# A change to a kernel

A Trainium2 kernel in raw Bass. Each change is traced through the code before it is run; then its result is given, and at the end why.

## The kernel

This version passes the check below. Parts that the changes do not touch are left out, as marked.

~~~python
from contextlib import ExitStack
import concourse.bass as bass
from concourse import mybir
ALU = mybir.AluOpType
ACT = mybir.ActivationFunctionType
# ... lines 6 to 11 stand in the diff
P = 128
NORM_EPS = 1e-5
LORA_SCALING = 2.0
# ... lines 15 to 22 left out
def lm_tower(nc, x, base, lora_a, lora_b, wq, wk, wv, wo, norm_w, w_gate, w_up, w_down, out):
    B, S = x.shape
    D = base.shape[1]
    R = lora_a.shape[1]
    DH = norm_w.shape[0]
    H = D // DH
    FF = w_gate.shape[0]
    TILES = B * S // P
    CHUNKS = S // P
    KD = D // P
    MF = FF // P
    HG = P // DH
    NG = H // HG
    DV = DH + 1
    SW = HG * DV
    GT = 4
    GW = GT * P
    GROUPS = TILES // GT
    GF = MF * GW
    HALF = GF // 2
    OT = D // P
# ... lines 44 to 49 stand in the diff
            return ctx.enter_context(nc.sbuf_tensor(name, shape, dt))
        def sem(name):
            return ctx.enter_context(nc.semaphore(name))
        big = sb("big", [P, GROUPS * GF])
# ... lines 54 to 59 stand in the diff
        up_lo = sb("up_lo", [P, KD, FF], F16)
        gate_hi = sb("gate_hi", [P, KD, FF], F16)
        gate_lo = sb("gate_lo", [P, KD, FF], F16)
        down_hi = sb("down_hi", [P, MF, D], F16)
        down_lo = sb("down_lo", [P, MF, D], F16)
        absmax = sb("absmax", [P, TILES])
        up_absmax = sb("up_absmax", [P, 2 * GROUPS])
        maxima = sb("maxima", [P, 4])
        top = sb("top", [P, 4])
        pick = sb("pick", [P, 4])
        scales = sb("scales", [P, 32])
        idx = sb("idx", [P, TILES], I32)
        table_loader = sb("table_loader", [P, 1])
        idx_slot = sb("idx_slot", [P, GT], I32)
        stats6 = sb("stats6", [P, 2, 6])
        meanvar = sb("meanvar", [P, 2, 2, 2])
        vareps = sb("vareps", [P, 2, 2])
        rstd = sb("rstd", [P, 2, 2])
        ssq = sb("ssq", [P, H])
        denom2 = sb("denom2", [P, H])
        meansq = sb("meansq", [P, 2, H])
        onorm = sb("onorm", [P, 2, H])
        big_at = [0]
        def in_big(shape):
            n = 1
            for k in shape:
                n *= k
            v = big[:, big_at[0]:big_at[0] + n]
            big_at[0] += n
            assert big_at[0] <= GROUPS * GF
            names = "abcd"[:len(shape)]
            if len(shape) == 1:
                return v
            return v.rearrange(f"p ({' '.join(names)}) -> p {' '.join(names)}",
# ... lines 94 to 101 stand in the diff
        v_ring = in_big([GT, H, DV])
        qkt_ring = in_big([GT, 2 * NG, P])
# ... lines 104 to 110 stand in the diff
        xn2 = in_big([2, D])
        xreg32 = xregion[:].bitcast(F32)
        x_at = [0]
        def in_x(n):
            v = xreg32[:, x_at[0]:x_at[0] + n]
            x_at[0] += n
            assert x_at[0] <= KD * TILES * P
            return v
        wq_t = in_x(KD * D).bitcast(F16).rearrange("p (a k n) -> p a k n", a=2, k=KD)
        wkv_t = in_x(KD * 2 * D).bitcast(F16).rearrange("p (a k n) -> p a k n", a=2, k=KD)
# ... lines 121 to 126 stand in the diff
        quant32 = quant[:].bitcast(F32)
        xn2_t = quant32[:, 0:KD * TILES * P].rearrange("p (k n) -> p k n", k=KD)
        attn_nat = quant32[:, KD * TILES * P:KD * TILES * P + 4 * KD * D].rearrange(
            "p (w k n) -> p w k n", w=4, k=KD)
        x16 = quant[:, 2 * KD * TILES * P:2 * KD * TILES * P + 2 * KD * GW].rearrange(
# ... lines 132 to 134 left out
        idx_rows = big[0:TILES, big_at[0] + 3 * NBLK:big_at[0] + 3 * NBLK + P]
        idx_raw = big[0:TILES, big_at[0] + 3 * NBLK + P:big_at[0] + 3 * NBLK + 2 * P].bitcast(I32)
        xh = xregion[:, 0:KD * TILES * P].rearrange("p (k n) -> p k n", k=KD)
        xl = xregion[:, KD * TILES * P:2 * KD * TILES * P].rearrange("p (k n) -> p k n", k=KD)
        assert KD * FF == HALF
# ... lines 140 to 143 left out
        res = xregion[:, 4 * GF:4 * GF + 4 * GT * D].bitcast(F32).rearrange(
            "p (s t d) -> p s t d", s=2, t=GT)
        o16 = quant[:, 0:2 * GF].rearrange("p (s m n) -> p s m n", s=2, m=MF)
        scores_ps = ctx.enter_context(nc.psum_tensor("scores_ps", [P, HG, 512], F32))
        side_ps = ctx.enter_context(nc.psum_tensor("side_ps", [P, 4, 512], F32))
        kv_bank, qws_bank, lo_bank, turn_bank = (side_ps[:, n, :] for n in range(4))
        banks = [scores_ps[:, n, :] for n in range(HG)] + [kv_bank, qws_bank, lo_bank, turn_bank]
        SET = MF // 2
        assert MF == 6
        def mlp_bank(m):
            return (scores_ps, side_ps)[m // SET][:, m % SET, :]
# ... lines 155 to 160 stand in the diff
        ident_ready = sem("ident_ready")
        consts_ready = sem("consts_ready")
        pool_chain = sem("pool_chain")
# ... lines 164 to 169 stand in the diff
        attn_w_lo = sem("attn_w_lo")
        ffn_w_quantised = sem("ffn_w_quantised")
        ffn_w_turned = sem("ffn_w_turned")
# ... lines 173 to 178 left out
        maxima_turned = sem("maxima_turned")
        pick_ready = sem("pick_ready")
        top_spread = sem("top_spread")
# ... lines 182 to 187 stand in the diff
        h_ready = sem("h_ready")
        stats_done = sem("stats_done")
        meanvar_done = sem("meanvar_done")
# ... lines 191 to 207 left out
        meansq_ready = sem("meansq_ready")
        onorm_ready = sem("onorm_ready")
        o_n_ready = sem("o_n_ready")
# ... lines 211 to 217 stand in the diff
        h2_ready = sem("h2_ready")
        h2_stored = [sem(f"h2_stored{n}") for n in range(GT)]
        stats2_done = sem("stats2_done")
# ... lines 221 to 261 left out
        def fixed(n):
            return isinstance(n, int)
        def at(start, n):
            return slice(start, start + n) if fixed(start) else bass.ds(start, n)
        def due(g, c):
            return not fixed(g) or 0 <= GT * g + c < TILES
        def tile_wait(eng, s, g, c, per=1):
            if not fixed(g):
                eng.wait_ge(s, g * (GT * per) + (c + 1) * per)
            elif GT * g + c >= 0:
                eng.wait_ge(s, min(GT * g + c + 1, TILES) * per)
        def slot_wait(eng, s, g, c, per):
            eng.wait_ge(s, g * per + (c // GT + 1) * per)
        def hold_on_constant(eng):
            eng.wait_ge(consts_ready, 1)
# ... lines 277 to 284 left out
        def half_due(q, c):
            return not fixed(q) or 0 <= SLOTS * q + c < HALVES
        def half_wait(eng, s, q, c):
            if not fixed(q) or SLOTS * q + c >= 0:
                eng.wait_ge(s, q * SLOTS + (c + 1))
        def steps_on_act(q, c):
            return c % 2 == 1 and half_due(q, c) and not (fixed(q) and SLOTS * q + c == HALVES - 1)
# ... lines 292 to 308 left out
        def w_bank(n):
            return banks[n % HG].rearrange("p (k n) -> p k n", k=2)
        def weights_due(i):
            w = -1 if i is None else i - TILES
            return range(3 * w, 3 * w + 3) if 0 <= w < 3 else range(0)
        def attn_w_part(n, low):
            return (wq_t[:, low], wkv_t[:, low, :, 0:D], wkv_t[:, low, :, D:2 * D], wo_t[:, low])[n]
# ... lines 316 to 318 left out
        (S_X, C_X, S_UP, C_UP, S_GATE, C_GATE, S_SILU, C_SILU, S_PROD, C_PROD, S_OUT, UNITS, UNITS_SHARE,
         INVERSE) = (scales[:, n:n + 1] for n in range(14))
        EXP = scales[:, 14:18].bitcast(I32)
# ... lines 322 to 331 stand in the diff
                sp.dma_start(norm_col[r * DH:(r + 1) * DH, :],
                             norm_w.rearrange("(d o) -> d o", o=1)).then_inc(attn_w_loaded, 16)
            for n, w in enumerate((w_up, w_gate, w_down)):
                width = KD * FF
                sp.dma_start(ffn_nat[:, n * width:(n + 1) * width].rearrange("p (k n) -> p k n", n=w.shape[1]),
                             w.rearrange("(k p) n -> p k n", p=P)).then_inc(ffn_w_loaded, 16)
            def iteration(g, u):
                c = u - 3
                if due(g, c):
                    tile_wait(sp, h2_ready, g, c)
                    sp.dma_start(h2_dram[at(g * GT + c, 1)].rearrange("o p d -> p (o d)"),
                                 h_all[:, at(g * GT + c, 1), :].rearrange("p o d -> p (o d)")
                                 ).then_inc(h2_stored[c % GT], 16)
            run_pipeline(sp, iteration)
            for n in range(GT):
                sp.wait_ge(h2_stored[n], 16 * (TILES // GT))
            out_v = out.rearrange("b (c p) d -> b p c d", p=P)
            def load(pair, s):
                sp.dma_start(res[:, s], h2_dram[at(pair * 2 * GT + s * GT, GT)].rearrange("t p d -> p t d")
                             ).then_inc(res_loaded[s], 16)
            def store(pair, s):
                for b in range(B):
                    sp.dma_start(out_v[b, :, at(pair * 4 + s * 2, 2), :],
                                 res[:, s].rearrange("p (c b) d -> p b c d", b=B)[:, b]
                                 ).then_inc(out_stored[s], 16)
            sp.wait_ge(prod_max, 2 * GROUPS)
            load(0, 0)
            load(0, 1)
            def pair_of_groups(q):
                for s in range(2):
                    sp.wait_ge(out_ready, q * (2 * GT) + (s + 1) * GT)
                    store(q, s)
                for s in range(2):
                    sp.wait_ge(out_stored[s], q * 32 + 32)
                    load(q + 1, s)
            with sp.Fori(0, GROUPS // 2 - 1) as q:
                pair_of_groups(q)
            last = GROUPS // 2 - 1
            for s in range(2):
                sp.wait_ge(out_ready, last * 2 * GT + (s + 1) * GT)
                store(last, s)
            for s in range(2):
                sp.wait_ge(out_stored[s], 32 * (GROUPS // 2))
        @block.gpsimd
        def _(pool):
            chain = [0]
            def link(ins):
                chain[0] += 1
                ins.then_inc(pool_chain, 1)
                pool.wait_ge(pool_chain, chain[0])
# ... lines 382 to 387 stand in the diff
            link(pool.affine_select(out=causal.rearrange("p (n t) -> p n t", t=P),
# ... lines 389 to 415 stand in the diff
                    tile_wait(pool, vareps_ready, g, c)
                    if fetch:
                        tile_wait(pool, slot_ready, g, u + GT)
                    pool.tensor_tensor(rstd[:, c % 2, 0:1], vareps[:, c % 2, 0:1], minus_half[:, 0:1],
                                       ALU.pow).then_inc(rstd_ready, 1)
# ... lines 421 to 429 stand in the diff
                    pool.tensor_tensor(onorm[:, c % 2], meansq[:, c % 2], minus_half[:], ALU.pow
                                       ).then_inc(onorm_ready, 1)
                c = u - 3
                if due(g, c):
                    tile_wait(pool, vareps2_ready, g, c)
                    pool.tensor_tensor(rstd[:, c % 2, 1:2], vareps[:, c % 2, 1:2], minus_half[:, 0:1],
# ... lines 436 to 441 stand in the diff
            def copy(dst, src, scale=1.0):
                return act.activation(dst, src, ACT.Copy, scale=scale)
            act.wait_ge(attn_scales_ready, 1)
            for n in range(4):
                copy(attn_w_part(n, 0), attn_w_full(n), TO_F16_ATTN[:, n:n + 1]).then_inc(attn_w_hi, 1)
            act.wait_ge(consts_ready, 1)
            def two_blocks(bank, k=0):
                return bank[:, k * P:(k + KD) * P].rearrange("p (k n) -> p k n", k=KD)
            def iteration(g, u):
                for n in weights_due(GT * g + u - 1 if fixed(g) else None):
                    act.wait_ge(ffn_w_turned, n + 1)
                    copy(w_part(n, 0), w_bank(n)).then_inc(ffn_w_hi, 1)
                c = u
                if due(g, c):
                    tile_wait(act, kv_done, g, c)
                    copy(k_ring[:, c % GT], kv_bank[:, 0:D], FROM_F16_ATTN[:, K:K + 1]).then_inc(k_ready, 1)
                    copy(v_ring[:, c % GT, :, 0:DH], kv_bank[:, D:2 * D].rearrange("p (h d) -> p h d", h=H),
                         FROM_F16_ATTN[:, V:V + 1]).then_inc(v_ready, 1)
                    tile_wait(act, q_done, g, c)
                    copy(qkt_ring[:, c % GT, 0:NG], two_blocks(qws_bank), FROM_F16_ATTN[:, Q:Q + 1]
                         ).then_inc(q_t_ready, 1)
                c = u - 3
                if due(g, c):
                    tile_wait(act, o_turned, g, c)
                    copy(o_t[:, c % 2, 0], two_blocks(turn_bank), NORMED_TO_F16).then_inc(o_hi_ready, 1)
# ... lines 467 to 473 stand in the diff
                    copy(qkt_ring[:, c % GT, NG:2 * NG], two_blocks(kv_bank)).then_inc(k_t_ready, 1)
# ... lines 475 to 482 stand in the diff
                c = u + 1
                if due(g, c):
                    tile_wait(act, xn_turned, g, c)
                    copy(xn_t[:, c % 2, 0], two_blocks(turn_bank), NORMED_TO_F16).then_inc(xn_hi_ready, 1)
                c = u - 4
                if due(g, c):
                    hold_on_constant(act)
                    tile_wait(act, xn2_turned, g, c)
                    copy(xn2_t[:, :, at((g * GT + c) * P, P)], two_blocks(turn_bank, KD)
# ... lines 492 to 494 left out
            def quantise_x(n, s):
                hold_on_constant(act)
                if not fixed(n) or n >= 2:
                    act.wait_ge(xl_ready, n - 1)
                copy(x16[:, s], xn2_t[:, :, at(n * GW, GW)], C_X).then_inc(x16_ready, 1)
                hold_on_constant(act)
                act.wait_ge(x16_ready, n + 1)
                copy(xh[:, :, at(n * GW, GW)], x16[:, s]).then_inc(xh_ready, 1)
            def keep(n, p, at_bank=0, banks_kept=SET):
# ... lines 504 to 506 left out
                copy(big[:, at(n * GF + m * GW, banks_kept * GW)].rearrange("p (m n) -> p m n", n=GW),
# ... lines 508 to 512 left out
            def quantise_first_x():
                copy(x16[:, 0, 0], xn2_t[:, 0, 0:GW], C_X).then_inc(x16_first, 1)
                act.wait_ge(x16_first, 1)
                copy(xh[:, 0, 0:GW], x16[:, 0, 0]).then_inc(xh_first, 1)
                copy(x16[:, 0, 1], xn2_t[:, 1, 0:GW], C_X).then_inc(x16_ready, 1)
                act.wait_ge(x16_ready, 1)
                copy(xh[:, 1, 0:GW], x16[:, 0, 1]).then_inc(xh_ready, 1)
            quantise_first_x()
            for n in range(GT):
                act.wait_ge(h2_stored[n], 16 * (TILES // GT))
# ... lines 523 to 535 left out
            def gate_integers(q, c):
                if half_due(q, c):
                    hold_on_constant(act)
                    copy(half_of(quant, q, c), half_of(big, q, c), C_GATE).then_inc(gate_quantised, 1)
            def gate_half(q, s):
# ... lines 541 to 543 left out
                if half_due(q, c):
                    hold_on_constant(act)
                    half_wait(act, sig_ready, q, c)
                    copy(half_of(big_steps, q, c), half_of(big, q, c), SIG_STEPS).then_inc(steps_ready, 1)
# ... lines 548 to 563 left out
            def silu_half(q, c):
                hold_on_constant(act)
                copy(half_of(quant, q, c), half_of(big, q, c), C_SILU).then_inc(silu_quantised, 1)
# ... lines 567 to 576 left out
            def first_product_half():
                for m in range(SET):
                    whole = m == SET - 1
                    copy(o16[:, 0, m], big[:, m * GW:(m + 1) * GW], C_PROD).then_inc(
                        o16_ready if whole else o16_first, 1)
                    act.wait_ge(o16_ready if whole else o16_first, 1 if whole else m + 1)
                    copy(oh[:, 0, m], o16[:, 0, m]).then_inc(oh_ready if whole else oh_first, 1)
            def product_parts(q, s):
                for half in range(2):
# ... lines 586 to 592 left out
                    copy(o16[:, s, ms].rearrange("p m n -> p (m n)"),
                         big[:, at((q * SLOTS + c) * HALF, HALF)], C_PROD).then_inc(o16_ready, 1)
                    if half == 0 and (not fixed(q) or q >= 1):
                        act.wait_ge(down_done, q * (2 * GT) + (s - 1) * GT)
                    half_wait(act, o16_ready, q, c)
                    copy(oh[:, s, ms], o16[:, s, ms]).then_inc(oh_ready, 1)
# ... lines 599 to 603 left out
        def _(dve):
            chain = [0]
            def link(ins):
                chain[0] += 1
                ins.then_inc(dve_chain, 1)
                dve.wait_ge(dve_chain, chain[0])
            barriers = [0]
            def pick_largest(n, bank):
# ... lines 612 to 614 left out
                if n > 1:
                    link(find)
                    find = dve.tensor_scalar(pick[0:n, 0:n], ident[0:n, 0:n], top[0:n, 0:1], None, ALU.mult)
                find.then_inc(pick_ready, 1)
            def units_of(one, two):
                link(dve.tensor_scalar(UNITS, one, two, None, ALU.mult))
                link(dve.tensor_scalar(UNITS_SHARE, UNITS, 1.0 / QMAX_ACT, None, ALU.mult))
            def largest_per_row(values, s, n):
                dve.wait_ge(s, n)
                dve.tensor_reduce(maxima[:, 0:1], values, AX.X, ALU.max).then_inc(maxima_ready, 1)
            def scale_from_top(scale, inverse):
                dve.wait_ge(top_spread, barriers[0])
                link(dve.tensor_scalar(scale, turn_bank[:, 0:1], UNITS_SHARE, MIN_SCALE, ALU.mult, ALU.max))
                link(dve.reciprocal(INVERSE, scale))
                dve.tensor_scalar(inverse, INVERSE, UNITS, None, ALU.mult).then_inc(scale_ready, 1)
            def scale_of(values, s, n, scale, inverse):
# ... lines 631 to 644 stand in the diff
                              ).then_inc(wo_normed_ready, 1)
            dve.wait_ge(wo_normed_ready, 1)
            dve.tensor_reduce(maxima[:, 3:4], wo_normed, AX.XY, ALU.max, apply_absolute_value=True
                              ).then_inc(maxima_ready, 1)
            pick_largest(4, turn_bank)
            def powers_of_two(largest, least, to, back, back_also, read):
# ... lines 651 to 654 left out
                link(dve.tensor_scalar(exp, to.bitcast(I32), 0x7F800000, None, ALU.bitwise_and))
                link(dve.tensor_scalar(back, exp.bitcast(F32), 2.0**-14 * back_also, None, ALU.mult))
                link(dve.tensor_scalar(exp, to.bitcast(I32), 23, 0xFF, ALU.logical_shift_right,
                                       ALU.bitwise_xor))
                link(dve.tensor_scalar(exp, exp, 23, None, ALU.logical_shift_left))
                return dve.tensor_scalar(to, exp.bitcast(F32), 2.0**13, None, ALU.mult)
            dve.wait_ge(top_spread, 1)
            powers_of_two(turn_bank[:, 0:4], 1e-30, TO_F16_ATTN, FROM_F16_ATTN, 1.0 / NORMED_TO_F16,
                          attn_maxima_read).then_inc(attn_scales_ready, 1)
            for n in range(4):
                dve.wait_ge(attn_w_hi, n + 1)
                dve.scalar_tensor_tensor(out=attn_w_part(n, 1), in0=attn_w_full(n), scalar=TO_F16_ATTN[:, n:n + 1],
                                         in1=attn_w_part(n, 0), op0=ALU.mult, op1=ALU.subtract
# ... lines 668 to 670 left out
            def of(w, values):
                return values[:, w * NBLK // 3:(w + 1) * NBLK // 3]
# ... lines 673 to 678 left out
            def last_maxima():
                link(block_maxima(2))
# ... lines 681 to 683 left out
                link(dve.tensor_scalar(step, step, 1.0 / QMAX_W, MIN_SCALE, ALU.mult, ALU.max))
                link(dve.reciprocal(rstep, step))
# ... lines 686 to 689 left out
            def matrix_scales():
                dve.wait_ge(top_spread, 2)
                link(powers_of_two(spare_scores[:, 0:3], MIN_SCALE * QMAX_W, TO_F16, FROM_F16, 1.0,
                                   ffn_maxima_read))
                for w in range(3):
                    last = dve.tensor_scalar(of(w, fstep), of(w, step), TO_F16[:, w:w + 1], None, ALU.mult)
                link(last)
            def times_step(w, s):
                return dve.tensor_tensor(of(w, blocks), of(w, blocks),
                                         of(w, s).unsqueeze(2).to_broadcast([P, NBLK // 3, QBLOCK]), ALU.mult)
            def rounded(w):
                link(times_step(w, rstep))
# ... lines 702 to 709 stand in the diff
                dve.bn_stats(stats6[:, which], h_all[:, at(g * GT + c, 1), :].rearrange("p o d -> p (o d)")
                             ).then_inc(done, 1)
            def norm_stats(g, c, which, sums, first, second):
# ... lines 713 to 718 left out
            def normed(g, c, which, dst, ready, done):
                tile_wait(dve, ready, g, c)
                dve.tensor_scalar(dst[:, c % 2:c % 2 + 1], h_all[:, at(g * GT + c, 1), :],
                                  meanvar[:, c % 2, which, 0:1], rstd[:, c % 2, which:which + 1],
                                  ALU.subtract, ALU.mult).then_inc(done, 1)
            def low_part(parts, c, ready):
                dve.scalar_tensor_tensor(out=parts[:, c % 2, 1], in0=turn_bank[:, 0:KD * P].rearrange(
                    "p (k n) -> p k n", k=KD), scalar=NORMED_TO_F16, in1=parts[:, c % 2, 0],
                    op0=ALU.mult, op1=ALU.subtract).then_inc(ready, 1)
            o_bank = lo_bank[:, 0:H * DV].rearrange("p (h d) -> p h d", h=H)
            def low_weights(i):
                for n in weights_due(i):
                    dve.wait_ge(ffn_w_hi, n + 1)
                    dve.tensor_tensor(w_part(n, 1), w_bank(n), w_part(n, 0), ALU.subtract).then_inc(ffn_w_lo, 1)
            def iteration(g, u):
                i = GT * g + u if fixed(g) else None
                if i != TILES + 3:
                    low_weights(None if i is None else i - 1)
                c = u - 3
                if due(g, c):
                    tile_wait(dve, onorm_ready, g, c)
                    dve.tensor_tensor(o_n[:, c % 2].rearrange("p (h d) -> p h d", h=H), o_bank[:, :, 0:DH],
                                      onorm[:, c % 2].unsqueeze(2).to_broadcast([P, H, DH]), ALU.mult
                                      ).then_inc(o_n_ready, 1)
                c = u - 4
                if due(g, c):
                    normed(g, c, 1, xn2, rstd2_ready, xn2_ready)
                c = u + 1
                if due(g, c):
                    slot_wait(dve, gathered[c % GT], g, c, 32)
                    tile_wait(dve, lora_done, g, c)
                    dve.tensor_tensor(h_all[:, at(g * GT + c, 1), :], base_ring[:, c % GT:c % GT + 1, :],
                                      lo_bank[:, 0:D].unsqueeze(1), ALU.add).then_inc(h_ready, 1)
                c = u - 3
                if due(g, c):
                    tile_wait(dve, o_hi_ready, g, c)
                    tile_wait(dve, lora_t_ready, g, u + 2)
# ... lines 756 to 760 left out
                if due(g, c):
                    hold_on_constant(dve)
                    tile_wait(dve, xn2_t_ready, g, c)
                    dve.tensor_reduce(absmax[:, at(g * GT + c, 1)], xn2_t[:, :, at((g * GT + c) * P, P)],
# ... lines 765 to 768 left out
                def mask_scores(half):
                    r = slice(2 * half, 2 * half + 2)
                    dve.tensor_tensor(probs[:, (u - 1) % 2, r].rearrange("p r n t -> p r (n t)"),
                                      scores_ps[:, r, 0:NG * P], causal.rearrange("p (r n) -> p r n", r=2),
                                      ALU.mult).then_inc(probs_ready, 1)
# ... lines 774 to 783 left out
                if i == TILES + 1:
                    rounded(2)
                elif i in (TILES - 1, TILES, TILES + 2):
                    times_step(min(i - (TILES - 1), 2), fstep).then_inc(ffn_w_quantised, 1)
                c = u - 2
                if due(g, c):
                    tile_wait(dve, squares_ready, g, c)
                    dve.tensor_scalar(denom2[:].unsqueeze(2), squares[:, c % 2, :, DH:DV], 1.0, NORM_EPS,
                                      ALU.max, ALU.mult).then_inc(denom2_done, 1)
                    dve.tensor_reduce(ssq[:], squares[:, c % 2, :, 0:DH], AX.X, ALU.add).then_inc(ssq_done, 1)
                    tile_wait(dve, ssq_done, g, c)
                    tile_wait(dve, denom2_done, g, c)
                    dve.scalar_tensor_tensor(out=meansq[:, c % 2], in0=ssq[:], scalar=1.0 / DH, in1=denom2[:],
                                             op0=ALU.mult, op1=ALU.add).then_inc(meansq_ready, 1)
# ... lines 798 to 803 left out
                if due(g, c):
                    tile_wait(dve, attn_done, g, c)
                    dve.scalar_tensor_tensor(out=h_all[:, at(g * GT + c, 1), :], in0=qws_bank[:, 0:D].unsqueeze(1),
                                             scalar=FROM_F16_ATTN[:, O:O + 1], in1=h_all[:, at(g * GT + c, 1), :],
# ... lines 808 to 813 stand in the diff
            units_of(ones[:, 0:1], 1.0)
            scale_of(absmax[:, 0:TILES], absmax_ready, TILES, S_X, C_X)
            low_weights(TILES + 2)
            dve.wait_ge(scale_ready, 1)
            def low_x(n, s):
                dve.wait_ge(xh_ready, n + 1)
                dve.tensor_tensor(xl[:, :, at(n * GW, GW)], x16[:, s], xh[:, :, at(n * GW, GW)], ALU.subtract
                                  ).then_inc(xl_ready, 1)
            def set_max(n, p, at_bank=0, banks_kept=SET, column=0):
# ... lines 823 to 825 left out
                dve.tensor_reduce(absmax[:, at(n * 2 + (p + column), 1)],
                                  big[:, at(n * GF + m * GW, banks_kept * GW)], AX.X, ALU.max,
# ... lines 828 to 848 left out
            def half_of(values, q, c):
                return values[:, at((q * SLOTS + c) * HALF, HALF)]
# ... lines 851 to 898 left out
            link(dve.tensor_scalar(S_OUT, S_PROD, FROM_F16[:, 2:3], None, ALU.mult))
            def low_product(q, s):
                for half in range(2):
                    ms = slice(half * MF // 2, (half + 1) * MF // 2)
                    half_wait(dve, oh_ready, q, 2 * s + half)
                    dve.tensor_tensor(ol[:, s % 2, ms], o16[:, s % 2, ms], oh[:, s % 2, ms], ALU.subtract
                                      ).then_inc(ol_ready, 1)
            def finish(q, s):
                dve.wait_ge(res_loaded[s], q * 16 + 16)
                for t in range(GT):
                    dve.wait_ge(down_done, q * (2 * GT) + (s * GT + t + 1))
                    dve.scalar_tensor_tensor(out=res[:, s, t], in0=banks[(s * GT + t) % 8][:, 0:D],
                                             scalar=S_OUT, in1=res[:, s, t], op0=ALU.mult, op1=ALU.add
# ... lines 912 to 921 left out
        def _(pe):
            barriers = [0]
            def turn_maxima(n, bank):
                barriers[0] += 1
                pe.wait_ge(maxima_ready, barriers[0])
                pe.transpose(bank[0:n, 0:P], maxima[:, 0:n], ident[:]).then_inc(maxima_turned, 1)
# ... lines 928 to 931 left out
            def spread_largest():
                turn_maxima(1, turn_bank)
                spread_pick(1, turn_bank)
# ... lines 935 to 941 stand in the diff
                        last = pe.transpose(banks[n][:, k * D + o * P:k * D + (o + 1) * P],
                                            attn_nat[:, n, o, k * P:(k + 1) * P], ident[:])
                last.then_inc(attn_w_turned, 1)
            pe.wait_ge(consts_ready, 1)
            pe.wait_ge(idx_ready, 1)
            turn_maxima(4, turn_bank)
            spread_pick(4, turn_bank)
            def turn_weights(n):
                which, k0 = n // 3, 2 * (n % 3)
                nat = ffn_nat[:, which * KD * FF:(which + 1) * KD * FF]
                for a in range(2):
                    for b in range(2):
                        if which < 2:
                            src = nat.rearrange("p (o n) -> p o n", n=D)[:, k0 + b, a * P:(a + 1) * P]
                        else:
                            src = nat.rearrange("p (o n) -> p o n", n=FF)[:, b, (k0 + a) * P:(k0 + a + 1) * P]
                        last = pe.transpose(w_bank(n)[:, a, b * P:(b + 1) * P], src, ident[:])
                last.then_inc(ffn_w_turned, 1)
            pe.wait_ge(lora_b_ready, 1)
            pe.wait_ge(idx_ready, 1)
            pe.wait_ge(attn_maxima_read, 1)
            def iteration(g, u):
                i = GT * g + u if fixed(g) else None
# ... lines 965 to 967 left out
                if due(g, c):
# ... lines 969 to 975 left out
                    for k in range(KD):
                        last = pe.matmul(kv_bank, x_t[:, 1, k], wkv_t[:, 0, k], start=False,
                                         stop=(k == KD - 1))
                    last.then_inc(kv_done, 1)
                    tile_wait(pe, h2_ready, g, u - 4)
                    if fixed(g):
                        tile_wait(pe, state_kept, g, u - 3)
                        tile_wait(pe, q_t_ready, g, u - 1)
                    for n in range(NG):
                        cols = slice(n * P, (n + 1) * P)
                        for k in range(KD):
                            first = n == 0 and k == 0
                            pe.matmul(qws_bank[:, cols], wq_t[:, 0, k, cols], x_t[:, 0, k], start=first, stop=False,
                                      skip_group_check=True)
                            pe.matmul(qws_bank[:, cols], wq_t[:, 1, k, cols], x_t[:, 0, k], start=False, stop=False,
                                      skip_group_check=True)
                            last = pe.matmul(qws_bank[:, cols], wq_t[:, 0, k, cols], x_t[:, 1, k], start=False,
                                             stop=(k == KD - 1), skip_group_check=True)
                    last.then_inc(q_done, 1)
# ... lines 995 to 998 left out
                def scores(n):
# ... lines 1000 to 1003 left out
                    for r in range(HG):
                        rows = slice(r * DH, (r + 1) * DH)
                        last = pe.matmul(scores_ps[:, r, n * P:(n + 1) * P], qkt_ring[rows, (u - 1) % GT, NG + n],
                                         qkt_ring[rows, (u - 1) % GT, n], start=True, stop=True)
                    if n == NG - 1:
                        last.then_inc(scores_done, 1)
                if due(g, u - 1):
                    scores(0)
                if i == TILES:
                    scores(1)
                def lora_term():
                    c = u + 1
                    if due(g, c):
                        tile_wait(pe, lora_t_ready, g, c)
# ... lines 1018 to 1024 stand in the diff
                def free_turn_bank():
                    tile_wait(pe, xn_lo_ready, g, u)
                    if fixed(g):
                        tile_wait(pe, xn2_t_ready, g, u - 5)
                        tile_wait(pe, lora_t_ready, g, u + 1)
                        tile_wait(pe, o_lo_ready, g, u - 4)
# ... lines 1031 to 1040 stand in the diff
                    free_turn_bank()
                    for k in range(KD):
                        last = pe.transpose(turn_bank[:, k * P:(k + 1) * P], o_n[:, c % 2, k * P:(k + 1) * P],
                                            ident[:])
                    last.then_inc(o_turned, 1)
                if i != -1:
                    lora_term()
                if due(g, u - 1) and i != TILES:
                    scores(1)
                c = u
                if due(g, c):
                    tile_wait(pe, v_ready, g, c)
                    for n in range(NG):
                        last = pe.transpose(kv_bank[:, n * P:(n + 1) * P], k_ring[:, c % GT, n * P:(n + 1) * P],
                                            ident[:])
                    last.then_inc(k_turned, 1)
                c = u - 2
                if due(g, c):
                    tile_wait(pe, state_ready, g, u - 4)
                    tile_wait(pe, h_ready, g, u + 1)
                    if fixed(g):
                        tile_wait(pe, o_n_ready, g, u - 3)
                    for n in range(NG):
                        pe.matmul(lo_bank[:, n * SW:(n + 1) * SW], qkt_ring[:, c % GT, n], state[:, c % B, n],
                                  start=(n == 0), stop=False, skip_group_check=True)
                    tile_wait(pe, q_t_ready, g, u)
                    if fixed(g):
                        tile_wait(pe, h2_ready, g, u - 4)
                    for n in range(NG):
                        last = pe.matmul(qws_bank[:, n * SW:(n + 1) * SW], k_ring[:, c % GT, n * P:(n + 1) * P],
                                         v_ring[:, c % GT, n * HG:(n + 1) * HG].rearrange("p h d -> p (h d)"),
                                         start=(n == 0), stop=(n == NG - 1), skip_group_check=True)
                    last.then_inc(state_done, 1)
                    tile_wait(pe, probs_ready, g, c, 2)
                    for h in range(H):
                        last = pe.matmul(lo_bank[:, h * DV:(h + 1) * DV], probs[:, c % 2, h % HG, h // HG],
                                         v_ring[:, c % GT, h], start=False, stop=(h == H - 1),
                                         skip_group_check=True)
                    last.then_inc(o_done, 1)
                def turn_bank_read():
                    tile_wait(pe, o_lo_ready, g, u - 3)
                    if fixed(g):
                        tile_wait(pe, lora_t_ready, g, u + 2)
# ... lines 1084 to 1086 left out
                if due(g, c):
                    tile_wait(pe, xn2_ready, g, c)
                    turn_bank_read()
                    for k in range(KD):
                        last = pe.transpose(turn_bank[:, (KD + k) * P:(KD + k + 1) * P],
                                            xn2[:, c % 2, k * P:(k + 1) * P], ident[:])
                    last.then_inc(xn2_turned, 1)
                c = u + 1
                if due(g, c):
                    tile_wait(pe, xn_ready, g, c)
                    turn_bank_read()
                    for k in range(KD):
                        last = pe.transpose(turn_bank[:, k * P:(k + 1) * P], xn[:, c % 2, k * P:(k + 1) * P],
                                            ident[:])
                    last.then_inc(xn_turned, 1)
                c = u - 3
                if due(g, c):
                    tile_wait(pe, o_lo_ready, g, c)
                    tile_wait(pe, state_kept, g, u - 2)
                    if fixed(g):
                        tile_wait(pe, h2_ready, g, u - 4)
                    for k in range(KD):
                        for a, b in ((0, 0), (0, 1), (1, 0)):
                            last = pe.matmul(qws_bank[:, 0:D], o_t[:, c % 2, a, k], wo_t[:, b, k],
                                             start=(k == 0 and a + b == 0), stop=(k == KD - 1 and a == 1))
                    last.then_inc(attn_done, 1)
                for n in weights_due(i):
                    pe.wait_ge(ffn_w_quantised, n // 3 + 1)
                    pe.wait_ge(probs_ready, 2 * TILES)
                    if n >= HG:
                        pe.wait_ge(ffn_w_lo, n - HG + 1)
                    turn_weights(n)
            run_pipeline(pe, iteration)
            def project(n, m, hi, lo, done, low_x=None):
                cols = slice(m * P, (m + 1) * P)
# ... lines 1122 to 1130 left out
                for k in range(KD):
                    last = pe.matmul(bank, hi[:, k, cols], xl[:, k, xs], start=False, stop=(k == KD - 1))
                last.then_inc(done, 1)
# ... lines 1134 to 1173 left out
            def down_pair(q):
                for s in range(2):
                    for half in range(2):
# ... lines 1177 to 1197 left out
                        for t in range(GT):
                            bank = banks[s * GT + t][:, 0:D]
                            for m in ms:
                                last = pe.matmul(bank, ol[:, s, m, t * P:(t + 1) * P], down_hi[:, m], start=False,
                                                 stop=(m == MF - 1))
                            if half:
                                last.then_inc(down_done, 1)
# ... lines 1205 to 1224 left out
~~~

## The check

Each version is built for the chip and then run in the instruction-level simulator with its race detector on. The run must end, and the outputs must be finite and agree with the reference within bounds. A version can fail by a data race, a semaphore race, a deadlock, NaN or inf, wrong values, a read of memory that it has not written, or a refusal by the build. The simulator fills memory that was never written with NaN and refuses most reads of bytes that still belong to an earlier tile.

## Change 1, to the kernel above

~~~diff
--- before.py
+++ after.py
@@ -6,6 +6,7 @@
 AX = mybir.AxisListType
 F32 = mybir.dt.float32
 F16 = mybir.dt.float16
+BF16 = mybir.dt.bfloat16
 I16 = mybir.dt.int16
 U16 = mybir.dt.uint16
 I32 = mybir.dt.int32
@@ -44,6 +45,7 @@
     SLOTS = 4
     HALVES = 2 * GROUPS
     assert B == 2 and KD == 2 and NG == 2 and MF % 3 == 0 and TILES % GT == 0 and R <= 32
+    LORA_B_COPIES = 3 * 32 // R
     h2_dram = nc.dram_tensor("h2_kept", (TILES, P, D), F32, kind="Internal").ap()
     with ExitStack() as ctx:
         def sb(name, shape, dt=F32):
@@ -54,6 +56,7 @@
         quant = sb("quant", [P, GROUPS * GF], I16)
         xregion = sb("xregion", [P, 2 * KD * TILES * P], F16)
         ident = sb("ident", [P, P])
+        ident_bf = sb("ident_bf", [P, P], BF16)
         ones = sb("ones", [P, P])
         minus_half = sb("minus_half", [P, H])
         up_hi = sb("up_hi", [P, KD, FF], F16)
@@ -94,8 +97,10 @@
                                **{c: k for c, k in zip(names[1:], shape[1:])})
         h_all = in_big([TILES, D])
         base_ring = in_big([GT, D])
-        lora_ring = in_big([GT, R])
-        lora_t = in_big([2, P])
+        PARTS = 3
+        assert R * (PARTS + 1) == 32
+        lora_all = in_big([TILES, PARTS + 1, R])
+        lora_t = in_big([2 * P // 2]).bitcast(BF16).rearrange("p (s n) -> p s n", s=2)
         xn = in_big([2, D])
         xn_t = in_big([2 * KD * P]).bitcast(F16).rearrange("p (s a k n) -> p s a k n", s=2, a=2, k=KD)
         k_ring = in_big([GT, D])
@@ -104,7 +109,6 @@
         probs = in_big([2, HG, NG, P])
         state = in_big([B, NG, SW])
         state_new = in_big([2, NG, SW])
-        diag = in_big([NG, SW])
         squares = in_big([2, H, DV])
         o_n = in_big([2, D])
         o_t = in_big([2 * KD * P]).bitcast(F16).rearrange("p (s a k n) -> p s a k n", s=2, a=2, k=KD)
@@ -121,6 +125,7 @@
         wo_t = in_x(KD * D).bitcast(F16).rearrange("p (a k n) -> p a k n", a=2, k=KD)
         wo_normed = in_x(KD * D).rearrange("p (k n) -> p k n", k=KD)
         lora_b2 = in_x(D)
+        lora_b_stack = in_x(D // 2).bitcast(BF16)
         causal = in_x(2 * NG * P)
         norm_col = in_x(1)
         ffn_nat = in_x(3 * KD * FF)
@@ -155,6 +160,7 @@
         def mlp_banks(m, n):
             return (scores_ps, side_ps)[m // SET][:, m % SET:m % SET + n, :]
         spare_scores = scores_ps[:, 0, NG * P:]
+        lora_bank = turn_bank[0:3 * 32, KD * P:KD * P + P // 2].bitcast(BF16)
         x_loaded = sem("x_loaded")
         attn_w_loaded = sem("attn_w_loaded")
         ffn_w_loaded = sem("ffn_w_loaded")
@@ -164,6 +170,7 @@
         idx_rows_ready = sem("idx_rows_ready")
         idx_turned = sem("idx_turned")
         idx_ready = sem("idx_ready")
+        lora_b_loaded = sem("lora_b_loaded")
         lora_b_ready = sem("lora_b_ready")
         attn_w_turned = sem("attn_w_turned")
         attn_w_hi = sem("attn_w_hi")
@@ -182,6 +189,8 @@
         scale_ready = sem("scale_ready")
         slot_ready = sem("slot_ready")
         gathered = [sem(f"gathered{n}") for n in range(GT)]
+        lora_gathered = [sem(f"lora_gathered{n}") for n in range(TILES // GT)]
+        lora_parted = sem("lora_parted")
         lora_turned = sem("lora_turned")
         lora_t_ready = sem("lora_t_ready")
         lora_done = sem("lora_done")
@@ -211,7 +220,6 @@
         o_turned = sem("o_turned")
         o_hi_ready = sem("o_hi_ready")
         state_done = sem("state_done")
-        state_masked = sem("state_masked")
         state_kept = sem("state_kept")
         state_ready = sem("state_ready")
         attn_done = sem("attn_done")
@@ -322,10 +330,15 @@
         TO_F16, FROM_F16 = scales[:, 18:21], scales[:, 21:24]
         TO_F16_ATTN, FROM_F16_ATTN = scales[:, 24:28], scales[:, 28:32]
         Q, K, V, O = range(4)
+        def top_half(values):
+            return values.bitcast(BF16).rearrange("p (n two) -> p n two", two=2)[:, :, 1]
+        lora_tops = lora_all.rearrange("p t a r -> p (t a r)").bitcast(BF16).rearrange(
+            "p (t a r two) -> p t a r two", a=PARTS + 1, r=R, two=2)[:, :, :, :, 1]
         @block.sync
         def _(sp):
             sp.dma_start(idx_raw, x.rearrange("b (c p) -> (b c) p", p=P)).then_inc(x_loaded, 16)
-            sp.dma_start(lora_b2[0:R, :], lora_b).then_inc(attn_w_loaded, 16)
+            for n in range(LORA_B_COPIES):
+                sp.dma_start(lora_b2[n * R:(n + 1) * R, :], lora_b).then_inc(lora_b_loaded, 16)
             for n, w in enumerate((wq, wk, wv, wo)):
                 sp.dma_start(attn_nat[:, n], w.rearrange("(k p) n -> p k n", p=P)).then_inc(attn_w_loaded, 16)
             for r in range(HG):
@@ -382,6 +395,9 @@
             link(pool.memset(ident[:], 0.0))
             pool.affine_select(out=ident[:], in_=ident[:], compare_op=ALU.not_equal, fill=1.0, base=0,
                                pattern=[[-1, P]], channel_multiplier=1).then_inc(ident_ready, 1)
+            pool.wait_ge(ident_ready, 1)
+            link(pool.tensor_copy(ident_bf[:], ident[:]))
+            link(pool.memset(lora_all, 0.0))
             link(pool.memset(ones[:], 1.0))
             link(pool.memset(minus_half[:], -0.5))
             link(pool.memset(causal, 1.0))
@@ -389,27 +405,30 @@
                                     in_=causal.rearrange("p (n t) -> p n t", t=P),
                                     compare_op=ALU.is_ge, fill=0.0, base=0, pattern=[[0, 2 * NG], [1, P]],
                                     channel_multiplier=-1))
-            link(pool.memset(diag, 0.0))
-            for r in range(HG):
-                link(pool.memset(diag[r * DH:(r + 1) * DH, :, r * DV:(r + 1) * DV], 1.0))
             link(pool.memset(state, 0.0))
+            link(pool.memset(state_new, 0.0))
             pool.memset(v_ring, 1.0).then_inc(consts_ready, 1)
             def gather(n):
-                for dst, table in ((base_ring, base), (lora_ring, lora_a)):
+                pool.indirect_dma_start(
+                    base_ring[:, n], None, base,
+                    bass.IndirectOffsetOnAxis(ap=idx_slot[:, n:n + 1], axis=0)).then_inc(gathered[n], 16)
+            def gather_lora(tiles):
+                for c in tiles:
                     pool.indirect_dma_start(
-                        dst[:, n], None, table,
-                        bass.IndirectOffsetOnAxis(ap=idx_slot[:, n:n + 1], axis=0)).then_inc(gathered[n], 16)
+                        lora_all[:, c, 0], None, lora_a,
+                        bass.IndirectOffsetOnAxis(ap=idx[:, c:c + 1], axis=0)).then_inc(lora_gathered[c // GT], 16)
             pool.wait_ge(idx_ready, 1)
             pool.tensor_copy(idx_slot[:], idx[:, 0:GT]).then_inc(slot_ready, GT)
+            gather_lora(range(GT))
             pool.wait_ge(slot_ready, GT)
             for n in range(GT):
                 gather(n)
+            gather_lora(range(GT, 2 * GT))
             def iteration(g, u):
                 fetch = due(g, u) and due(g, u + GT)
                 if fetch:
                     hold_on_constant(pool)
                     tile_wait(pool, h_ready, g, u)
-                    tile_wait(pool, lora_turned, g, u)
                     pool.tensor_copy(idx_slot[:, u:u + 1], idx[:, at(g * GT + u + GT, 1)]).then_inc(slot_ready, 1)
                 c = u + 1
                 if due(g, c):
@@ -421,9 +440,6 @@
                 c = u - 2
                 if due(g, c):
                     tile_wait(pool, state_kept, g, c)
-                    pool.tensor_tensor(state_new[:, c % 2], state_new[:, c % 2], diag, ALU.mult
-                                       ).then_inc(state_masked, 1)
-                    tile_wait(pool, state_masked, g, c)
                     pool.tensor_tensor(state[:, c % B], state[:, c % B], state_new[:, c % 2], ALU.add
                                        ).then_inc(state_ready, 1)
                     tile_wait(pool, meansq_ready, g, c)
@@ -436,6 +452,9 @@
                                        ALU.pow).then_inc(rstd2_ready, 1)
                 if fetch:
                     gather(u)
+                i = GT * g + u if fixed(g) else TILES
+                if i < GT:
+                    gather_lora(range((i + 4) * GT, (i + 5) * GT))
             run_pipeline(pool, iteration)
         @block.scalar
         def _(act):
@@ -467,7 +486,7 @@
                 c = u + 2
                 if due(g, c):
                     tile_wait(act, lora_turned, g, c)
-                    copy(lora_t[0:R, c % 2], turn_bank[0:R, KD * P:KD * P + P]).then_inc(lora_t_ready, 1)
+                    copy(lora_t[0:3 * 32, c % 2], lora_bank).then_inc(lora_t_ready, 1)
                 c = u
                 if due(g, c):
                     tile_wait(act, k_turned, g, c)
@@ -475,8 +494,12 @@
                 c = u - 2
                 if due(g, c):
                     tile_wait(act, state_done, g, c)
-                    copy(state_new[:, c % 2], qws_bank[:, 0:NG * SW].rearrange("p (n w) -> p n w", n=NG)
-                         ).then_inc(state_kept, 1)
+                    for r in range(HG):
+                        rows = slice(r * DH, (r + 1) * DH)
+                        cols = slice(r * DV, (r + 1) * DV)
+                        last = copy(state_new[rows, c % 2, :, cols],
+                                    qws_bank[rows, 0:NG * SW].rearrange("p (n w) -> p n w", n=NG)[:, :, cols])
+                    last.then_inc(state_kept, 1)
                     tile_wait(act, o_done, g, c)
                     act.activation(squares[:, c % 2], lo_bank[:, 0:H * DV].rearrange(
                         "p (h d) -> p h d", h=H), ACT.Square).then_inc(squares_ready, 1)
@@ -631,14 +654,31 @@
                 largest_per_row(values, s, n)
                 pick_largest(1, turn_bank)
                 scale_from_top(scale, inverse)
+            def part_lora(n):
+                tiles = slice(n * GT, (n + 1) * GT)
+                dve.wait_ge(lora_gathered[n], 16 * GT)
+                for k in range(PARTS - 1):
+                    link(dve.tensor_tensor(lora_all[:, tiles, k + 1], lora_all[:, tiles, k], lora_tops[:, tiles, k],
+                                           ALU.subtract))
+                dve.tensor_copy(lora_tops[:, tiles, PARTS], lora_tops[:, tiles, PARTS]).then_inc(lora_parted, 1)
+            def scale_lora_b():
+                dve.wait_ge(lora_b_loaded, 16 * LORA_B_COPIES)
+                link(dve.tensor_scalar(lora_b2[0:96, :], lora_b2[0:96, :], LORA_SCALING, None, ALU.mult))
+                dve.tensor_copy(lora_b_stack[0:32, :], top_half(lora_b2[0:32, :]))
+                for rows in (slice(32, 64), slice(64, 96)):
+                    link(dve.tensor_tensor(lora_b2[rows, :], lora_b2[rows, :], top_half(lora_b2[rows, :]),
+                                           ALU.subtract))
+                link(dve.tensor_copy(lora_b_stack[32:64, :], top_half(lora_b2[32:64, :])))
+                link(dve.tensor_tensor(lora_b2[64:96, :], lora_b2[64:96, :], top_half(lora_b2[64:96, :]),
+                                       ALU.subtract))
+                dve.tensor_copy(lora_b_stack[64:96, :], top_half(lora_b2[64:96, :])).then_inc(lora_b_ready, 1)
             dve.wait_ge(x_loaded, 16)
             dve.tensor_copy(idx_rows, idx_raw).then_inc(idx_rows_ready, 1)
             dve.wait_ge(idx_turned, 1)
             dve.tensor_copy(idx[:].rearrange("p (c b) -> p b c", b=B),
                             turn_bank[:, 0:TILES].rearrange("p (b c) -> p b c", b=B)).then_inc(idx_ready, 1)
-            dve.wait_ge(attn_w_loaded, 16 * (1 + 4 + HG))
-            dve.tensor_scalar(lora_b2[0:R, :], lora_b2[0:R, :], LORA_SCALING, None, ALU.mult
-                              ).then_inc(lora_b_ready, 1)
+            dve.wait_ge(attn_w_loaded, 16 * (4 + HG))
+            scale_lora_b()
             dve.tensor_reduce(maxima[:, 0:3], attn_nat[:, 0:3], AX.XY, ALU.max, apply_absolute_value=True)
             dve.wait_ge(attn_w_turned, 4)
             dve.tensor_scalar(wo_normed, banks[3].rearrange("p (k n) -> p k n", k=KD), norm_col, None, ALU.mult
@@ -702,8 +742,9 @@
                 link(dve.tensor_scalar(ffn_nat[:, w * KD * FF:(w + 1) * KD * FF],
                                        ffn_nat[:, w * KD * FF:(w + 1) * KD * FF], ROUNDER, -ROUNDER,
                                        ALU.add, ALU.add))
+            dve.wait_ge(consts_ready, 1)
+            part_lora(0)
             weight_steps = {-1: first_maxima, 0: last_maxima, 1: pick_matrix_maxima, 2: matrix_scales}
-            dve.wait_ge(consts_ready, 1)
             def norm_sums(g, c, which, ready, done):
                 hold_on_constant(dve)
                 tile_wait(dve, ready, g, c)
@@ -808,6 +849,9 @@
                                              op0=ALU.mult, op1=ALU.add).then_inc(h2_ready, 1)
                     norm_sums(g, c, 1, h2_ready, stats2_done)
                     norm_stats(g, c, 1, stats2_done, meanvar2_done, vareps2_ready)
+                if i is not None and 0 <= i < TILES // GT:
+                    for n in ((1, 2) if i == 0 else (i + 2,) if i + 2 < TILES // GT else ()):
+                        part_lora(n)
                 if i in weight_steps:
                     weight_steps[i]()
             run_pipeline(dve, iteration)
@@ -935,7 +979,7 @@
             pe.wait_ge(ident_ready, 1)
             pe.wait_ge(idx_rows_ready, 1)
             pe.transpose(turn_bank[:, 0:TILES], idx_rows, ident[0:TILES, 0:TILES]).then_inc(idx_turned, 1)
-            pe.wait_ge(attn_w_loaded, 16 * (1 + 4 + HG))
+            pe.wait_ge(attn_w_loaded, 16 * (4 + HG))
             for n in range(4):
                 for k in range(KD):
                     for o in range(OT):
@@ -1018,7 +1062,7 @@
                         tile_wait(pe, o_n_ready, g, u - 3)
                         if fixed(g):
                             tile_wait(pe, h_ready, g, u)
-                        pe.matmul(lo_bank[:, 0:D], lora_t[0:R, c % 2], lora_b2[0:R, :], start=True, stop=True
+                        pe.matmul(lo_bank[:, 0:D], lora_t[0:96, c % 2], lora_b_stack[0:96, :], start=True, stop=True
                                   ).then_inc(lora_done, 1)
                 if i == -1:
                     lora_term()
@@ -1031,10 +1075,12 @@
                 c = u + 2
                 if due(g, c):
                     hold_on_constant(pe)
-                    slot_wait(pe, gathered[c % GT], g, c, 32)
+                    slot_wait(pe, lora_parted, g, c, 1)
                     free_turn_bank()
-                    pe.transpose(turn_bank[0:R, KD * P:KD * P + P], lora_ring[:, c % GT], ident[:]
-                                 ).then_inc(lora_turned, 1)
+                    parts = lora_tops[:, at(g * GT + c, 1)].rearrange("p t a r -> p (t a r)")
+                    for n in range(PARTS):
+                        last = pe.transpose(lora_bank[32 * n:32 * (n + 1), :], parts, ident_bf[:])
+                    last.then_inc(lora_turned, 1)
                 c = u - 3
                 if due(g, c):
                     tile_wait(pe, o_n_ready, g, c)
~~~

### Trace

**1. Hunks, in order.**
- Adds BF16 and `LORA_B_COPIES = 3 * 32 // R`.
- Adds the `ident_bf` SBUF tensor.
- In `big`: `lora_ring` becomes `lora_all [TILES, 4, R]`, `lora_t` becomes bf16, `diag` goes.
- In `xregion`: `lora_b_stack`, D bf16 elements.
- `lora_bank`: a bf16 view of `turn_bank`, partitions 0 to 95, 64 words.
- Semaphores: adds `lora_b_loaded`, `lora_gathered[n]`, `lora_parted`; drops `state_masked`.
- `top_half` and `lora_tops`: strided bf16 views.
- SP: `lora_b` is loaded `LORA_B_COPIES` times, on its own semaphore.
- Pool: new copy and memsets, `gather` for base only, new `gather_lora`, no mask multiply, later groups gathered in `iteration`.
- ACT: `lora_t` copy of 96 rows; `state_new` written in HG diagonal blocks.
- DVE: `part_lora`, `scale_lora_b`, and their calls.
- PE: `attn_w_loaded` total, bf16 matmul, three bf16 transposes behind `lora_parted`.

**2. Shapes.** `banks` must be 8, so HG = 4, DH = 32; with NG = 2, H = 8 and D = 256. `assert R * (PARTS + 1) == 32` needs R = 8, and then `LORA_B_COPIES` = 12 and 12 × 8 = 96 rows. R is set by an input shape that is not printed, so that assert cannot be tested here. `big` changes by 32·TILES − 32 − 128 − 264 words. The Pool gathers imply TILES = 32 if the pipeline starts at i = −2: groups 0 and 1 up front, then (i + 4) for i = −2..3 gives 2..7. The growth is then 600 words. The `in_big` views total h_all 8192 plus 12496 = 20688 words, against 32 × 768 = 24576. That fits, with 3888 words left for the block arrays and the index rows.

**3. Constants.** Is `ident_bf` written before PE reads it? `pool.wait_ge(ident_ready, 1)` precedes the copy, the copy is linked, and `consts_ready` comes later on the same chain. PE has `pe.wait_ge(consts_ready, 1)`. The `lora_all` memset is linked before any gather. Closed by those waits.

**4. `scale_lora_b`.** Wait: `16 * LORA_B_COPIES` = 192, and 12 loads of 16 give 192. `attn_w_loaded` now gets 4 + HG loads, and both waits say `16 * (4 + HG)`. Rows 32 to 95 are reduced once, rows 64 to 95 twice, each behind `link`, so the stack holds first, second and third bf16 pieces. The copy into rows 0:32 has no increment of its own; the Trainium skill says VectorE is strict FIFO, and the last copy, which raises `lora_b_ready`, comes several linked instructions later. Both SBUF inputs of each subtract start in the same quadrant. Closed.

**5. The LoRA product.** `parts` is 32 bf16 values at a step of two: three pieces of 8 and 8 zeros. Three transposes place it at partitions 0, 32 and 64. Is the bf16 PSUM output legal? The skill's PSUM page lets a transpose write its input dtype, pairing 2-byte slots into aligned words; the run has 128 elements at unit step from word 256 of the bank, so every pair is aligned. A transpose may clear the bank's bits, but each other use of `turn_bank` in the pipeline is a transpose or a self-contained one, so no open sum is printed there. The 96-row matmul gives all nine products of pieces. Values hold.

**6. State mask.** Did the mask's removal lose zeros? `state_new` is zeroed before `consts_ready`, and ACT writes only rows r·32..r·32+31, columns r·33..r·33+32 for both n. The off-diagonal part stays 0. `state_masked` has no printed user left. Pool's add waits on `state_kept` directly, which the last of four FIFO activations raises. Closed by `last.then_inc(state_kept, 1)`.

**7. Counts of `lora_gathered` and `lora_parted`.** Each group has four gathers of 16, and `part_lora(n)` waits for `16 * GT` = 64. PE's `slot_wait(pe, lora_parted, g, c, 1)` asks for 1 at c = 0 and 2 at c = 4. `part_lora(0)` comes before the pipeline; i = 0 does groups 1 and 2; i = 5 does group 7. The last two need i = 4 and 5 to be traced with a fixed g. `run_pipeline` is left out, so that stays undecided.

**8. Counts of `gathered`.** Before the change `gather(n)` looped over `((base_ring, base), (lora_ring, lora_a))`, two DMAs with `.then_inc(gathered[n], 16)`: 32 per tile. After it there is one DMA, `base_ring[:, n]`, worth 16 per tile. Who waits?
- PE's `slot_wait(pe, gathered[c % GT], g, c, 32)` was replaced.
- DVE, at c = u + 1, still has `slot_wait(dve, gathered[c % GT], g, c, 32)`. No hunk covers it: the DVE hunks at 702 and 808 stand on either side.

Does another increment make up the difference? The new LoRA gathers raise `lora_gathered[c // GT]`, a different semaphore. The changed Pool block is printed and raises `gathered` only inside `gather`.

**9. First trip by hand.** Prologue: `for n in range(GT): gather(n)` brings `gathered[0..3]` to 16 each. DVE at g = −1, u = 3 has c = 4, which is tile 0: `slot_wait` gives −1·32 + (4 // 4 + 1)·32 = 32. The value is 16.

Can a second `gather(0)` supply the other 16? It is issued in Pool's iteration u = 0 under `fetch`, and before it stands `tile_wait(pool, h_ready, g, u)`, i.e. `h_ready` ≥ 1. `h_ready` for tile 0 is raised by the DVE `tensor_tensor` right behind the blocked wait. DVE waits for the second gather and that gather waits for DVE. The cycle closes.

**10. Other engines.** PE can finish the transpose for tile 0 and its `lora_term`, since `lora_parted` is 1 from before the pipeline; `lora_done` does not help DVE past `gathered[0]`. Pool's rstd work needs `vareps_ready`, which DVE computes from h. SP waits on `h2_ready`. All stop.

**11. Weighing.** The stall at DVE's first h tile is independent of timing: `gathered[0]` holds 16 and 32 is required. It comes before any output is stored and before groups 6 and 7 could matter. The unprinted R is the only earlier concern and nothing printed contradicts it. The forecast is a deadlock.

Verdict before the run: it deadlocks (chance of passing: 3 in 100).

### Result

The version was refused by the build.

~~~text
AssertionError: matmul with a register-addressed operand needs every operand at partition 0; out starts at partition 32
  line 965, in lm_tower: @block.tensor
  line 1165, in _: run_pipeline(pe, iteration)
  line 290, in run_pipeline: iteration(g, u)
  line 1082, in iteration: last = pe.transpose(lora_bank[32 * n:32 * (n + 1), :], parts, ident_bf[:])
~~~

## Trying a fix

The message refuses `pe.transpose(lora_bank[32 * n:32 * (n + 1), :], parts, ident_bf[:])`. In the loop `g` is a register, so `parts`, cut by `at(g * GT + c, 1)`, is register-addressed, while n = 1 puts the output at partition 32; n = 2 would use 64. The change set this off by replacing the fixed slot `lora_ring[:, c % GT]`. A repair needs one partition-0 transpose with all 96 columns. `part_lora` can lay three copies of the 32 columns side by side, needing no new semaphore. Behind it waits the stall of steps 8 and 9: DVE's `gathered` wait must count 16. Step 7 left groups 6 and 7 open; if likely only i up to 3 is traced there, two groups per iteration finish them.

~~~diff
--- before.py
+++ after.py
@@ -114,4 +114,5 @@
         o_t = in_big([2 * KD * P]).bitcast(F16).rearrange("p (s a k n) -> p s a k n", s=2, a=2, k=KD)
         xn2 = in_big([2, D])
+        lora_stack = in_big([TILES * PARTS * 16]).bitcast(BF16).rearrange("p (t n k) -> p t n k", n=PARTS, k=32)
         xreg32 = xregion[:].bitcast(F32)
         x_at = [0]
@@ -661,5 +662,8 @@
                     link(dve.tensor_tensor(lora_all[:, tiles, k + 1], lora_all[:, tiles, k], lora_tops[:, tiles, k],
                                            ALU.subtract))
-                dve.tensor_copy(lora_tops[:, tiles, PARTS], lora_tops[:, tiles, PARTS]).then_inc(lora_parted, 1)
+                tops = lora_tops[:, tiles].rearrange("p t a r -> p t (a r)")
+                for k in range(PARTS - 1):
+                    link(dve.tensor_copy(lora_stack[:, tiles, k], tops))
+                dve.tensor_copy(lora_stack[:, tiles, PARTS - 1], tops).then_inc(lora_parted, 1)
             def scale_lora_b():
                 dve.wait_ge(lora_b_loaded, 16 * LORA_B_COPIES)
@@ -787,5 +791,5 @@
                 c = u + 1
                 if due(g, c):
-                    slot_wait(dve, gathered[c % GT], g, c, 32)
+                    slot_wait(dve, gathered[c % GT], g, c, 16)
                     tile_wait(dve, lora_done, g, c)
                     dve.tensor_tensor(h_all[:, at(g * GT + c, 1), :], base_ring[:, c % GT:c % GT + 1, :],
@@ -851,5 +855,5 @@
                     norm_stats(g, c, 1, stats2_done, meanvar2_done, vareps2_ready)
                 if i is not None and 0 <= i < TILES // GT:
-                    for n in ((1, 2) if i == 0 else (i + 2,) if i + 2 < TILES // GT else ()):
+                    for n in range(2 * i + 1, min(2 * i + 3, TILES // GT)):
                         part_lora(n)
                 if i in weight_steps:
@@ -1078,8 +1082,6 @@
                     slot_wait(pe, lora_parted, g, c, 1)
                     free_turn_bank()
-                    parts = lora_tops[:, at(g * GT + c, 1)].rearrange("p t a r -> p (t a r)")
-                    for n in range(PARTS):
-                        last = pe.transpose(lora_bank[32 * n:32 * (n + 1), :], parts, ident_bf[:])
-                    last.then_inc(lora_turned, 1)
+                    parts = lora_stack[:, at(g * GT + c, 1)].rearrange("p t n k -> p (t n k)")
+                    pe.transpose(lora_bank, parts, ident_bf[:]).then_inc(lora_turned, 1)
                 c = u - 3
                 if due(g, c):
~~~

Every operand of the one transpose starts at partition 0, and its 96 output rows match the three blocks of `lora_b_stack`. `lora_stack` adds 1536 words to `big`, leaving 2352 for the block arrays and index rows; their exact size is left out. Pool issues group 6 at i = 2 and group 7 at i = 3, after waits that DVE feeds before `part_lora`. The remaining risk is a hidden race or build rule, so passing is likely but not sure. Chance of passing: 70 in 100.

The patched version passed the check.

The patch cures the fault: the build accepts the register-addressed transpose, and the whole check passed, though the patched version was not run on a chip. It costs 1536 words of `big` and two more copies per group. "A repair needs one partition-0 transpose" is too strong: a static-slot copy would also meet the rule. The `part_lora` schedule hunk rests on a guess at the left-out `run_pipeline`; no run tested it or the 16 alone.

## Why change 1 failed

The rule is the builder's own. It binds where `at` returns `bass.ds(start, n)`, in the rolled part of the pipeline; with an integer `g` it returns a plain slice, and the rule does not bind. Before the change the transpose was safe twice over: its slot was static, and its output began at partition 0.

On a chip. The build refuses this version, so no program exists and nothing reaches a chip.

The trace in hindsight. Step 5 went wrong. It placed the transposes "at partitions 0, 32 and 64" and tested the bf16 PSUM write, but did not ask whether `parts` was static. The `bass.ds(start, n)` branch of `at` stood in print; with the builder's rule known, it decides the case. The printed PE matmuls at offset partitions, such as `qkt_ring[rows, (u - 1) % GT, n]`, use static indices.

Step 11 was also wrong that R was the only earlier concern: a build refusal comes before any run. So its forecast of a deadlock named the wrong failure.

Steps 8 and 9 found a second fault. By the printed code that cycle is real, though no run showed it, since the build stopped first. The patched version does not have it: its wait reads `slot_wait(dve, gathered[c % GT], g, c, 16)`. The patched version finishes all groups by i = 3, whichever way step 7's open question falls.

To carry over. When a change makes a PE operand's index depend on a rolled loop's register, check that every operand of that matmul or transpose, the output included, starts at partition 0. Check it for the loop-body trip, as the rule does not bind trips with integer indices.
